# A change to a kernel

A Trainium2 kernel in raw Bass. Each change is traced through the code before it is run; then its result is given, and at the end why.

## The inputs

From the reference program:

~~~python
kernel_name = 'mk_flamingo_gated_d1_seqx_r2_8a8de3'
~~~

The reference program's inputs, by name, type and shape:

~~~text
x: float32 [8, 224, 2048]
ctx_1024: float32 [8, 750, 512]
mask_SxS2_ff0: float32 [224, 750]
g_xattn: float32 [1]
g_ffn: float32 [1]
L0_ffn_Wq: float32 [64, 2048]
L0_ffn_Wr: float32 [48, 64]
L0_ffn_aux_keys: float32 [512, 64]
L0_ffn_aux_values: float32 [512, 2048]
L0_ffn_Wvd: float32 [128, 2048]
L0_ffn_Wvu: float32 [2048, 128]
L0_ffn_Wu1: float32 [512, 2048]
L0_ffn_bu1: float32 [512]
L0_ffn_Wu2: float32 [1, 512]
L0_ffn_bu2: float32 [1]
L0_ffn_gate_w1: float32 []
L0_ffn_gate_bias: float32 []
L0_ffn_log_rel: float32 [512]
~~~

## The kernel

This version passes the check below. Parts that the changes do not touch are left out, as marked.

~~~python
from contextlib import ExitStack
import concourse.bass as bass
from concourse import mybir
ALU = mybir.AluOpType
ACT = mybir.ActivationFunctionType
AX = mybir.AxisListType
F32 = mybir.dt.float32
BF16 = mybir.dt.bfloat16
BATCH, SEQ, HID = 8, 224, 2048
CTX, CDIM = 750, 512
HEADS, KV = 32, 8
REP = HEADS // KV
D = HID // HEADS
HALF = SEQ // 2
NCH = 6
TC = CTX // NCH
GROUPS = BATCH * KV
NHALF = 2 * GROUPS
PAIRS = GROUPS // 2
PER_PAIR = 2 * 2 * REP
PAIRS_A_BATCH = PAIRS // BATCH
GW = REP * D
EPS = 1e-5
BOT, RDIM, NSLOT, TOPK, VB, F1 = 64, 48, 512, 8, 128, HID // 4
KC = HID // 128
FFN_TILES = 2 * BATCH
ROWS = BATCH * SEQ
TAU_LOW, TAU_HIGH, EARLY_EXIT = 0.5, 2.0, 0.05
ARENA = 19280
STAGE_SLOTS = 3
V2_TURNS = {(0, 3): range(0, 2), (1, 0): range(2, 5), (1, 1): range(5, 8)}
GATE_EXP = 11
GATE_BASE = 19
def high(ap):
    return ap.bitcast(BF16)[..., 1::2]
def flamingo_block(nc, x, k_t, v_rows, mask, g_x, av_t, wvd_t, w1_t, wq_t, wr, keys_t, log_rel, b1, w2, wvu_t, scalars, out):
    with ExitStack() as ctx:
        def sb(name, shape, dt=F32):
            return ctx.enter_context(nc.sbuf_tensor(name, shape, dt))
        def pb(name, shape):
            return ctx.enter_context(nc.psum_tensor(name, shape, F32))
        def sem(name):
            return ctx.enter_context(nc.semaphore(name))
        x_sb = sb("x_sb", [HALF, GROUPS * 2 * GW])
        ident = sb("ident", [128, 128])
        tanh_gx = sb("tanh_gx", [HALF, 1])
        stats = sb("stats", [HALF, 2, PAIRS, 6])
# ... lines 48 to 54 left out
        arena = sb("arena", [128, ARENA])
        used = {"attention": 0, "ffn": 0}
        def carve(phase, shape, dt=F32):
            words = 1
            for n in shape[1:]:
                words *= n
            words = words * (2 if dt == BF16 else 4) // 4
            at = used[phase]
            used[phase] = at + words
            assert used[phase] <= ARENA, (phase, used[phase])
            ap = arena[0:shape[0], at:at + words]
            ap = ap.bitcast(BF16) if dt == BF16 else ap
            if len(shape) == 3:
                ap = ap.rearrange("p (a b) -> p a b", a=shape[1])
            elif len(shape) == 4:
                ap = ap.rearrange("p (a b c) -> p a b c", a=shape[1], b=shape[2])
            elif len(shape) == 5:
                ap = ap.rearrange("p (a b c d) -> p a b c d", a=shape[1], b=shape[2], c=shape[3])
            return ap
        mask_sb = carve("attention", [HALF, 2, CTX])
        k_raw = carve("attention", [128, 2, CTX])
        k_hi = carve("attention", [128, 2, CTX], BF16)
        k_lo = carve("attention", [128, 2, CTX], BF16)
        v_raw = carve("attention", [TC, 2, NCH, D])
        v_hi = carve("attention", [TC, 2, NCH, D + 1], BF16)
        v_lo = carve("attention", [TC, 2, NCH, D], BF16)
        q_rows = carve("attention", [HALF, 2, REP, 2, D])
        q_t = carve("attention", [128, 2, REP * HALF], BF16)
        s_sb = carve("attention", [HALF, 4, CTX])
        row_max = carve("attention", [HALF, 4, 1])
        p_sb = carve("attention", [TC, 4, NCH * HALF])
        p_lo = carve("attention", [TC, 4, NCH * HALF], BF16)
        r_den = carve("attention", [HALF, 2, REP])
        w1_hi = carve("ffn", [128, KC, F1], BF16)
        w1_lo = carve("ffn", [128, KC, F1], BF16)
        wq_cat = carve("ffn", [128, KC, 2 * BOT], BF16)
        h_rows = carve("ffn", [HALF, 2, 2 * GW])
        h_hi = carve("ffn", [128, 4, 4, HALF], BF16)
        h_lo = carve("ffn", [128, 4, 4, HALF], BF16)
        keys_aug = carve("ffn", [128, NSLOT])
        rk_aug = carve("ffn", [128, NSLOT])
        v2 = carve("ffn", [128, 4, VB])
        b1_rows = carve("ffn", [HALF, F1])
        w2_rows = carve("ffn", [HALF, F1])
        stage_at = used["ffn"]
        z_all = carve("ffn", [128, 2 * BATCH * HALF])
# ... lines 101 to 110 left out
        z_cur = arena[:, HID:HID + 2 * HALF].rearrange("p (h c) -> p h c", h=2)
        assert used["attention"] <= stage_at
        stage = arena[:, stage_at:stage_at + 2 * 4 * F1].rearrange("p (s k n) -> p s k n", s=2, k=4)
        slots = arena[:, stage_at:stage_at + STAGE_SLOTS * (2 * NSLOT + 2 * VB)].rearrange("p (s n) -> p s n", s=STAGE_SLOTS)
# ... lines 115 to 136 left out
        psum = pb("psum", [128, 8, 512])
        score_ps = psum[:, 0:4, :].rearrange("p (s c) n -> p s c n", s=2)
        tr_ps = psum[:, 4:6, :]
        mix_ps = psum[:, 6:8, :]
        consts_set = sem("consts_set")
        ident_ready = sem("ident_ready")
        paddings_set = sem("paddings_set")
        gx_loaded = sem("gx_loaded")
        gx_tanh = sem("gx_tanh")
        x_first = [sem(f"x_first{i}") for i in range(PAIRS_A_BATCH)]
        x_next = sem("x_next")
        mask_loaded = sem("mask_loaded")
        norm_summed = sem("norm_summed")
        meanvar_done = sem("meanvar_done")
        window_copied = sem("window_copied")
        rstd_done = sem("rstd_done")
        veps_done = sem("veps_done")
        norm_set = sem("norm_set")
        k_loaded = [sem("k_loaded0"), sem("k_loaded1")]
        v_loaded = [sem("v_loaded0"), sem("v_loaded1")]
        k_hi_done = sem("k_hi_done")
        k_split = sem("k_split")
        v_hi_done = sem("v_hi_done")
        v_split = sem("v_split")
        q_staged = sem("q_staged")
        q_turned = sem("q_turned")
        q_hi_done = sem("q_hi_done")
        q_split = sem("q_split")
        scored = sem("scored")
        wait_over = sem("wait_over")
        maxed = sem("maxed")
        shifted_v = sem("shifted_v")
        shifted_a = sem("shifted_a")
        turned = sem("turned")
        exped = sem("exped")
        p_split = sem("p_split")
        mixed = sem("mixed")
        den_done = sem("den_done")
        x_added = sem("x_added")
        out_stored = sem("out_stored")
        stage_loaded = [sem("stage_loaded0"), sem("stage_loaded1")]
        weights_loaded = sem("weights_loaded")
        rows_loaded = sem("rows_loaded")
        rel_loaded = sem("rel_loaded")
        v2_loaded = [sem(f"v2_loaded{i}") for i in range(STAGE_SLOTS)]
        v2_ready = sem("v2_ready")
# ... lines 183 to 229 left out
        def shifts_on_act(k):
            return k % 2 == 1
        def sweep(eng, step, ahead=None):
            for k in range(-8, 0):
                step(0, k, False)
            parts = ((0, PAIRS - 1),) if ahead is None else ((0, PAIRS - PAIRS_A_BATCH), (PAIRS - PAIRS_A_BATCH, PAIRS - 1))
            for first, end in parts:
                with eng.Fori(first, end) as pair:
                    for k in range(PER_PAIR):
                        if ahead is not None and end == PAIRS - PAIRS_A_BATCH:
                            ahead(pair, k)
                        step(pair, k, False)
            for k in range(PER_PAIR + 2):
                step(PAIRS - 1, k, True)
        def sweep_tiles(eng, step):
            for i in (-1, 0, 1):
                step(0, i)
            with eng.Fori(1, BATCH - 1) as b:
                for i in range(2):
                    step(b, i)
            for i in range(4):
                step(BATCH - 1, i)
        def in_range(b, i):
            return not isinstance(b, int) or 0 <= 2 * b + i < FFN_TILES
        def from_tile(b, i, first):
            return not isinstance(b, int) or 2 * b + i >= first
        def rows_of(b, i):
            flat = x_sb[:, bass.ds(b * (2 * HID) + i // 2 * (2 * HID), 2 * HID)]
            return flat.rearrange("p (g h c) -> p g h c", g=KV, h=2)[:, :, i % 2, :]
        def count(pair, per_pair, local):
            return pair * per_pair + local
        def pair_of_x(pair):
            return x_sb[:, bass.ds(pair * (4 * GW), 4 * GW)]
        def x_rows(pair):
            return x[bass.ds(pair, 1)].rearrange("o p n -> (o p) n")
        @block.sync
        def _(sp):
            for i in (0, 2):
                sp.dma_start(pair_of_x(i), x_rows(i)).then_inc(x_first[i], 16)
            def load(pair, u):
                g = count(pair, 2, u)
                for part in range(2):
                    sp.dma_start(k_raw[D * part:D * part + D, u, :], k_t[bass.ds(g, 1)].rearrange("o d t -> (o d) t")).then_inc(k_loaded[u], 16)
                sp.dma_start(v_raw[:, u], v_rows[bass.ds(g, 1)].rearrange("o p (c d) -> (o p) c d", c=NCH)).then_inc(v_loaded[u], 16)
            load(0, 0)
            load(0, 1)
            sp.dma_start(pair_of_x(PAIRS_A_BATCH), x_rows(PAIRS_A_BATCH)).then_inc(x_next, 16)
            for i in range(2):
                sp.dma_start(stage[:, i], w1_t[i]).then_inc(stage_loaded[i], 16)
            for dst, src in ((wr_t[0:BOT], wr), (scal, scalars)):
                sp.dma_start(dst[:], src).then_inc(small_loaded, 16)
            for first, end in ((1, PAIRS - PAIRS_A_BATCH), (PAIRS - PAIRS_A_BATCH, PAIRS)):
                with sp.Fori(first, end) as pair:
                    if end < PAIRS:
                        sp.wait_ge(x_next, count(pair, 16, 0))
                        sp.dma_start(pair_of_x(pair + PAIRS_A_BATCH), x_rows(pair + PAIRS_A_BATCH)).then_inc(x_next, 16)
                    for u in range(2):
                        sp.wait_ge(k_split, count(pair, 2, u - 1))
                        sp.wait_ge(v_split, count(pair, 2, u - 1))
                        load(pair, u)
            sp.wait_ge(x_added, NHALF)
            sp.dma_start(keys_aug[0:BOT, :], keys_t).then_inc(weights_loaded, 16)
            sp.dma_start(wq_raw, wq_t).then_inc(weights_loaded, 16)
            sp.dma_start(b1_rows, b1).then_inc(rows_loaded, 16)
            sp.dma_start(w2_rows, w2).then_inc(rows_loaded, 16)
            for i in range(2, 4):
                sp.wait_ge(w1_split, i - 1)
                sp.dma_start(stage[:, i % 2], w1_t[i]).then_inc(stage_loaded[i % 2], 16)
            sp.wait_ge(pads_set, 1)
            sp.dma_start(keys_aug[BOT:BOT + 1, :], log_rel).then_inc(rel_loaded, 16)
            sp.dma_start(rk_aug[BOT:BOT + 1, :], log_rel).then_inc(rel_loaded, 16)
            sp.wait_ge(w1_split, 4)
            for i in range(KC // 2):
                if i >= STAGE_SLOTS:
                    sp.wait_ge(v2_piece, i - STAGE_SLOTS + 1)
                slot = i % STAGE_SLOTS
# ... lines 306 to 309 left out
            with sp.Fori(0, BATCH) as b:
                sp.wait_ge(y_done, b * 2 + 2)
                sp.dma_start(out[bass.ds(b, 1)].rearrange("o p g h c -> (o p) (g h c)"),
                             x_sb[:, bass.ds(b * (2 * HID), 2 * HID)]).then_inc(out_stored, 16)
            sp.wait_ge(out_stored, 16 * BATCH)
        @block.gpsimd
        def _(pool):
            pool.memset(ident[:, :], 0.0).then_inc(consts_set, 1)
            pool.wait_ge(consts_set, 1)
            pool.affine_select(out=ident[:, :], in_=ident[:, :], compare_op=ALU.not_equal, fill=1.0,
                               base=0, pattern=[[-1, 128]], channel_multiplier=1).then_inc(ident_ready, 1)
            pool.memset(minus_half[:, :], -0.5).then_inc(consts_set, 1)
            pool.wait_ge(consts_set, 2)
            def root(pair):
                pool.wait_ge(veps_done, count(pair, 1, 2))
                pool.tensor_tensor(rstd[:, :], veps[:, :], minus_half[:, :], ALU.pow).then_inc(rstd_done, 1)
            root(-1)
            def step(pair, k, last):
                n = k + 2
                if n >= 0 and not (last and n >= PER_PAIR):
                    pool.wait_ge(exped, count(pair, 16, n + 1))
                    pool.tensor_tensor(p_lo[:, n % 4, :], p_sb[:, n % 4, :], high(p_sb[:, n % 4, :]),
                                       ALU.subtract).then_inc(p_split, 1)
                if k in (-7, 2, 10):
                    g = (k + 7) // 8 if k > 0 else 0
                    if not (last and g >= 2):
                        pool.wait_ge(v_hi_done, count(pair, 2, g + 1))
                        pool.tensor_tensor(v_lo[:, g % 2], v_raw[:, g % 2], v_hi[:, g % 2, :, 0:D],
                                           ALU.subtract).then_inc(v_split, 1)
            sweep(pool, step, lambda pair, k: root(pair) if k == 7 else None)
            pool.memset(half2[:, :], -0.5).then_inc(consts_set, 1)
            pool.memset(ones[:, :], 1.0).then_inc(ones_set, 1)
            pool.wait_ge(consts_set, 3)
            def norm(b, i):
                if in_range(b, i + 1):
                    pool.wait_ge(ve2_done, count(b, 2, i + 2))
                    if from_tile(b, i, 0):
                        pool.wait_ge(h_staged, count(b, 8, 4 * i + 4))
                    pool.tensor_tensor(rs2[:, :], ve2[:, :], half2[:, :], ALU.pow).then_inc(rs2_done, 1)
            sweep_tiles(pool, norm)
        @block.scalar
        def _(act):
            act.dma_start(tanh_gx[:, :], g_x).then_inc(gx_loaded, 16)
            for i in (1, 3):
                act.dma_start(pair_of_x(i), x_rows(i)).then_inc(x_first[i], 16)
            act.dma_start(mask_sb[:, :, :], mask).then_inc(mask_loaded, 16)
            act.wait_ge(gx_loaded, 16)
            act.activation(tanh_gx[:, :], tanh_gx[:, :], ACT.Tanh).then_inc(gx_tanh, 1)
            def step(pair, k, last):
                h = {-7: 0, -3: 1}.get(k, (k - 2) // 4 + 2 if k >= 0 and k % 4 == 3 else None)
                if h is not None and not (last and h >= 4):
                    act.wait_ge(q_turned, count(pair, 4, h + 1))
                    act.activation(q_t[:, h % 2, :], mix_ps[:, (h + 1) % 2, 0:REP * HALF], ACT.Copy).then_inc(q_hi_done, 1)
                if k in (-8, 1, 9):
                    g = (k + 7) // 8 if k > 0 else 0
                    if not (last and g >= 2):
                        u = g % 2
                        act.wait_ge(k_loaded[u], count(pair, 32, 32 * (g // 2 + 1)))
                        if k > 0:
                            act.wait_ge(scored, count(pair, 16, 8 * g - 8))
                        act.activation(k_hi[:, u, :], k_raw[:, u, :], ACT.Copy).then_inc(k_hi_done, 1)
                        act.wait_ge(v_loaded[u], count(pair, 16, 16 * (g // 2 + 1)))
                        if k > 0:
                            act.wait_ge(mixed, count(pair, 4, 2 * g - 2))
                        if k < 0:
                            act.wait_ge(paddings_set, 1)
                        act.activation(v_hi[:, u, :, 0:D], v_raw[:, u], ACT.Copy).then_inc(v_hi_done, 1)
                n = k + 3
                if shifts_on_act(n) and n >= 0 and not (last and n >= PER_PAIR):
                    act.wait_ge(maxed, count(pair, 16, n + 1))
                    act.activation(s_sb[:, n % 4, :], s_sb[:, n % 4, :], ACT.Identity, bias=row_max[:, n % 4, :],
                                   scale=-1.0).then_inc(shifted_a, 1)
                n = k + 2
                if n >= 0 and not (last and n >= PER_PAIR):
                    act.wait_ge(turned, count(pair, 16, n + 1))
                    act.activation(p_sb[:, n % 4, :].rearrange("p (a c) -> p a c", a=2),
                                   tr_ps[0:TC, :, 0:NCH // 2 * HALF], ACT.Exp,
                                   scale=-1.0 if shifts_on_act(n) else 1.0).then_inc(exped, 1)
            sweep(act, step)
            act.wait_ge(x_added, NHALF)
            for i in range(4):
                act.wait_ge(stage_loaded[i % 2], 16 * (1 + i // 2))
                act.activation(w1_hi[:, 4 * i:4 * i + 4, :], stage[:, i % 2], ACT.Copy).then_inc(w1_hi_done, 1)
                if i == 1:
                    act.wait_ge(weights_loaded, 32)
                    act.activation(wq_cat[:, :, 0:BOT], wq_raw, ACT.Copy).then_inc(wq_hi_done, 1)
                    act.wait_ge(rk_summed, 1)
                    act.wait_ge(pads_set, 1)
                    act.activation(keys_aug[0:BOT, :], keys_aug[0:BOT, :], ACT.Copy, scale=float(BOT) ** -0.5).then_inc(tables_ready, 1)
                    act.activation(rk_aug[0:RDIM, :], psum[0:RDIM, 5, :], ACT.Copy, scale=float(RDIM) ** -0.5).then_inc(tables_ready, 1)
            def ffn(b, i):
                for j in range(4):
                    if in_range(b, i + 1):
# ... lines 403 to 405 left out
                        act.activation(h_hi[:, j], psum[:, j % 2, 0:4 * HALF].rearrange("p (k n) -> p k n", k=4),
                                       ACT.Copy).then_inc(h_hi_done, 1)
                    if in_range(b, i - 1) and j == 0:
                        act.wait_ge(rq_summed, count(b, 2, i))
                        act.activation(rq_aug[0:RDIM, :], psum[0:RDIM, 5, 0:HALF], ACT.Copy).then_inc(rq_ready, 1)
                    if in_range(b, i - 2) and j == 1:
                        act.wait_ge(z_summed, count(b, 2, i - 1))
                        act.activation(z_all[:, bass.ds(b * (2 * HALF) + (i - 2) * HALF, HALF)],
                                       psum[:, 6, 0:HALF], ACT.Copy).then_inc(z_ready, 1)
                    if isinstance(b, int) and 2 * b + i == 1 and j == 1:
                        act.wait_ge(v2_piece, KC // 2)
                        act.activation(v2, psum[:, 6, :].rearrange("p (m n) -> p m n", m=4), ACT.Copy).then_inc(v2_ready, 1)
                    if in_range(b, i - 1) and j == 3:
                        act.wait_ge(selected, count(b, 2, i))
                        act.activation(w_rows, logits, ACT.Exp, bias=neg_top[:, :], accum_out=w_sum[:, :]).then_inc(weighed, 1)
                        act.wait_ge(w_turned, count(b, 2, i))
                        act.activation(w_t, psum[:, 6, 0:4 * HALF].rearrange("p (m n) -> p m n", m=4), ACT.Copy).then_inc(w_t_ready, 1)
                if in_range(b, i):
                    act.wait_ge(quarter_summed, count(b, 8, 4 * i + 4))
                    act.activation(q_tmp, psum[BOT:2 * BOT, 3, 0:HALF], ACT.Copy).then_inc(q_half, 1)
                    act.wait_ge(preact_done, count(b, 2, i + 1))
                    act.activation(g_rows, g_rows, ACT.Gelu_apprx_tanh).then_inc(gelu_done, 1)
# ... lines 428 to 437 left out
            def base(b, i):
                at = count(b, 2 * HALF, i * HALF)
                if not isinstance(b, int) or b > 0:
                    act.wait_ge(aux_summed, b * 2 + i - 1)
                act.activation(z_cur[:, i, :], z_all[:, bass.ds(at, HALF)], ACT.Copy).then_inc(z_copied, 1)
                act.activation(rows_of(b, i), rows_of(b, i), ACT.Identity, bias=gate[:, 9, bass.ds(b * 2 + i, 1)],
                               scale=gate[:, 8, bass.ds(b * 2 + i, 1)]).then_inc(base_done, 1)
            for i in range(2):
                base(0, i)
            with act.Fori(1, BATCH) as b:
                for i in range(2):
                    base(b, i)
        @block.tensor
        def _(pe):
            pe.wait_ge(ident_ready, 1)
            def turn_q(pair, h):
                pe.wait_ge(q_staged, count(pair, 4, h + 1))
                if not isinstance(pair, int) or 4 * pair + h >= 3:
                    pe.wait_ge(x_added, count(pair, 4, h - 2))
                for r in range(REP):
                    mm = pe.transpose(mix_ps[:, (h + 1) % 2, r * HALF:(r + 1) * HALF],
                                      q_rows[:, h % 2, r].rearrange("p a d -> p (a d)"), ident[0:HALF, 0:HALF])
                mm.then_inc(q_turned, 1)
            def score(pair, n):
                h, u = n // 4, n // 8 % 2
                if n % 8 == 0:
                    pe.wait_ge(k_split, count(pair, 2, n // 8 + 1))
                if n % 4 == 0:
                    pe.wait_ge(q_split, count(pair, 4, h + 1))
                if not isinstance(pair, int) or n >= 2:
                    pe.wait_ge(maxed, count(pair, 16, n - 1))
                q = q_t[:, h % 2, (n % 4) * HALF:(n % 4 + 1) * HALF]
                for i, part in enumerate((k_hi, k_lo)):
                    for c in range(2):
                        mm = pe.matmul(score_ps[0:HALF, n % 2, c, 0:CTX // 2], q,
                                       part[:, u, c * (CTX // 2):(c + 1) * (CTX // 2)], start=(i == 0), stop=(i == 1))
                mm.then_inc(scored, 1)
            def turn(pair, n):
                if shifts_on_act(n):
                    pe.wait_ge(shifted_a, count(pair, 8, n // 2 + 1))
                else:
                    pe.wait_ge(shifted_v, count(pair, 8, n // 2 + 1))
                if not isinstance(pair, int) or n >= 1:
                    pe.wait_ge(exped, count(pair, 16, n))
                for c in range(NCH):
                    at = c % 3 * HALF
                    mm = pe.transpose(tr_ps[0:TC, c // 3, at:at + HALF], s_sb[:, n % 4, c * TC:(c + 1) * TC],
                                      ident[0:HALF, 0:HALF])
                mm.then_inc(turned, 1)
            def mix(pair, n, last):
                h, u = n // 4, n // 8 % 2
                if n % 8 == 0:
                    pe.wait_ge(v_split, count(pair, 2, n // 8 + 1))
                if n % 4 == 0 and not (last and h + 1 >= 4):
                    pe.wait_ge(q_split, count(pair, 4, h + 2))
                pe.wait_ge(p_split, count(pair, 16, n + 1))
                at = n % 4 * (D + 1)
                for c in range(NCH):
                    hi = high(p_sb[:, n % 4, c * HALF:(c + 1) * HALF])
                    lo = p_lo[:, n % 4, c * HALF:(c + 1) * HALF]
                    pe.matmul(mix_ps[0:HALF, h % 2, at:at + D + 1], hi, v_hi[:, u, c, :],
                              start=(c == 0), stop=False, skip_group_check=True)
                    pe.matmul(mix_ps[0:HALF, h % 2, at:at + D], hi, v_lo[:, u, c, :],
                              start=False, stop=False, skip_group_check=True)
                    mm = pe.matmul(mix_ps[0:HALF, h % 2, at:at + D + 1], lo, v_hi[:, u, c, :],
                                   start=False, stop=(c == NCH - 1), skip_group_check=True)
                if n % 4 == 3:
                    mm.then_inc(mixed, 1)
            def step(pair, k, last):
                n = k + 4
                if n >= 0 and not (last and n >= PER_PAIR):
                    score(pair, n)
                h = {-7: 0, -6: 1}.get(k, k // 4 + 2 if k >= 0 and k % 4 == 2 else None)
                if h is not None and not (last and h >= 4):
                    turn_q(pair, h)
                n = k + 2
                if n >= 0 and not (last and n >= PER_PAIR):
                    turn(pair, n)
                if k >= 0 and not (last and k >= PER_PAIR):
                    mix(pair, k, last)
            sweep(pe, step)
            pe.wait_ge(x_added, NHALF)
            pe.wait_ge(weights_loaded, 32)
            pe.wait_ge(small_loaded, 32)
            pe.matmul(psum[0:RDIM, 5, :], wr_t[0:BOT, :], keys_aug[0:BOT, :], start=True, stop=True).then_inc(rk_summed, 1)
            def sum_v2(pieces):
                for i in pieces:
                    pe.wait_ge(v2_loaded[i % STAGE_SLOTS], 32 * (1 + i // STAGE_SLOTS))
                    for kk in range(2):
                        for m in range(4):
                            mm = pe.matmul(psum[:, 6, m * 128:(m + 1) * 128], av_stage[:, i % STAGE_SLOTS, kk, m * 128:(m + 1) * 128],
                                           wvd_stage[:, i % STAGE_SLOTS, kk, :], start=(i == 0 and kk == 0 and m == 0),
                                           stop=(i == KC // 2 - 1 and kk == 1), skip_group_check=True)
                    mm.then_inc(v2_piece, 1)
            def turn_h(b, i, j):
                pe.wait_ge(h_staged, count(b, 8, 4 * i + j + 1))
                if from_tile(b, i, 1) or j >= 2:
                    pe.wait_ge(h_split, count(b, 8, 4 * i + j - 1))
                for k in range(4):
                    mm = pe.transpose(psum[:, j % 2, k * HALF:(k + 1) * HALF],
                                      h_rows[:, j % 2, k * 128:(k + 1) * 128], ident[0:HALF, 0:HALF])
                mm.then_inc(h_turned, 1)
            def sum_quarter(b, i, j):
                pe.wait_ge(h_split, count(b, 8, 4 * i + j + 1))
# ... lines 542 to 554 left out
                for kk in range(4):
                    k = 4 * j + kk
                    for n, h in enumerate((h_hi, h_lo)):
                        mm = pe.matmul(psum[:, 3, 0:HALF], wq_cat[:, k, :], h[:, j, kk, :], start=(k == 0 and n == 0),
                                       stop=(k == KC - 1 and n == 1))
                mm.then_inc(quarter_summed, 1)
            def ffn(b, i):
                for j in range(4):
# ... lines 563 to 568 left out
                    if in_range(b, i - 1) and j == 0:
                        pe.wait_ge(q_ready, count(b, 2, i))
                        if from_tile(b, i, 2):
                            pe.wait_ge(selected, count(b, 2, i - 1))
                        pe.matmul(psum[0:RDIM, 5, 0:HALF], wr_t[:, :], q_aug, start=True, stop=True).then_inc(rq_summed, 1)
                    if in_range(b, i - 2) and j == 0:
                        pe.wait_ge(w_t_ready, count(b, 2, i - 1))
                        if isinstance(b, int):
                            pe.wait_ge(v2_ready, 1)
                        for m in range(4):
                            mm = pe.matmul(psum[:, 6, 0:HALF], v2[:, m, :], w_t[:, m, :], start=(m == 0), stop=(m == 3))
                        mm.then_inc(z_summed, 1)
                    if in_range(b, i - 1) and j == 1:
                        pe.wait_ge(rq_ready, count(b, 2, i))
# ... lines 583 to 585 left out
                        pe.matmul(psum[0:HALF, 4, :], rq_aug, rk_aug, start=True, stop=True)
                        pe.matmul(psum[0:HALF, 5, :], q_aug, keys_aug, start=True, stop=True).then_inc(routed, 1)
                    if in_range(b, i - 1) and j == 3:
                        pe.wait_ge(weighed, count(b, 2, i))
# ... lines 590 to 593 left out
                        for m in range(4):
                            mm = pe.transpose(psum[:, 6, m * HALF:(m + 1) * HALF], w_rows[:, m * 128:(m + 1) * 128],
                                              ident[0:HALF, 0:HALF])
                        mm.then_inc(w_turned, 1)
            pe.wait_ge(paddings_set, 2)
            sweep_tiles(pe, ffn)
            pe.wait_ge(gate_v, 2)
            pe.wait_ge(ones_set, 1)
            pe.matmul(psum[0:HALF, 0, 0:1], ones[:, :], gate[:, 2, 0:1], start=True, stop=True).then_inc(mean_summed, 1)
            pe.wait_ge(gate_v, GATE_BASE)
            pe.wait_ge(wvu_loaded, 16)
            def aux(b, i):
                pe.wait_ge(z_copied, b * 2 + i + 1)
                if not isinstance(b, int) or b > 0:
                    pe.wait_ge(y_done, b * 2 + i - 1)
                for n in range(4):
                    mm = pe.matmul(psum[0:HALF, 4 * i + n, :], z_cur[:, i, :], wvu[:, n * 512:(n + 1) * 512], start=True, stop=True)
                mm.then_inc(aux_summed, 1)
            for i in range(2):
                aux(0, i)
# ... lines 614 to 617 left out
        def _(dve):
            def wait_alone(s, value):
                dve.wait_ge(s, value)
                dve.sem_inc(wait_over, 1)
            dve.memset(v_hi[:, :, :, :], 1.0).then_inc(paddings_set, 1)
            dve.memset(wr_t[BOT:128, :], 0.0).then_inc(paddings_set, 1)
            def norm_stats(pair, h):
                groups = pair_of_x(pair).rearrange("p (g h c) -> p g h c", g=2, h=2)
                dve.bn_stats(stats[:, h, bass.ds(pair, 1), :].rearrange("p o n -> p (o n)"), groups[:, :, h, :]).then_inc(norm_summed, 1)
            def norm_mean(pair):
                dve.wait_ge(norm_summed, count(pair, 2, 2 * PAIRS_A_BATCH + 2))
                dve.tensor_copy(window[:, :, :, :], stats[:, :, bass.ds(pair + 1, PAIRS_A_BATCH), :]).then_inc(window_copied, 1)
                wait_alone(window_copied, count(pair, 1, 2))
                for h in range(2):
                    dve.bn_aggr(meanvar[:, h, :], window[:, h, :, :]).then_inc(meanvar_done, 1)
            def norm_eps(pair):
                dve.wait_ge(meanvar_done, count(pair, 2, 4))
                dve.tensor_scalar(veps[:, :], meanvar[:, :, 1], EPS, None, ALU.add).then_inc(veps_done, 1)
                dve.tensor_copy(ln_mean[:, bass.ds(pair + PAIRS_A_BATCH, 1), :].rearrange("p o h -> p (o h)"), meanvar[:, :, 0]).then_inc(norm_set, 1)
            def norm_scale(pair):
                dve.wait_ge(rstd_done, count(pair, 1, 2))
                dve.tensor_scalar(ln_scale[:, bass.ds(pair + PAIRS_A_BATCH, 1), :].rearrange("p o h -> p (o h)"), rstd[:, :],
                                  float(D) ** -0.5, None, ALU.mult).then_inc(norm_set, 1)
            for i in range(PAIRS_A_BATCH):
                dve.wait_ge(x_first[i], 16)
# ... lines 643 to 648 left out
            def ahead(pair, k):
                if k == 0:
                    dve.wait_ge(x_next, count(pair, 16, 16))
                    norm_stats(pair + PAIRS_A_BATCH, 0)
                elif k == 4:
                    norm_stats(pair + PAIRS_A_BATCH, 1)
                elif k == 6:
                    norm_mean(pair)
                    norm_eps(pair)
                elif k == 9:
                    norm_scale(pair)
                    dve.wait_ge(norm_set, count(pair, 2, 4))
            dve.wait_ge(mask_loaded, 16)
            dve.wait_ge(gx_tanh, 1)
            def stage_q(pair, h):
                if not isinstance(pair, int) or h >= 2:
                    dve.wait_ge(q_turned, count(pair, 4, h - 1))
                slot = (pair + h // 4) // PAIRS_A_BATCH * PAIRS_A_BATCH + PAIRS_A_BATCH - 1
                at = count(pair, 4 * GW, h * GW)
                mcol = ln_mean[:, :, :].rearrange("p a h -> p (a h)")[:, bass.ds(slot * 2 + h % 2, 1)]
                scol = ln_scale[:, :, :].rearrange("p a h -> p (a h)")[:, bass.ds(slot * 2 + h % 2, 1)]
                dve.tensor_scalar(q_rows[:, h % 2], x_sb[:, bass.ds(at, GW)].rearrange("p (r d) -> p r d", r=REP).unsqueeze(2).broadcast_to([HALF, REP, 2, D]),
                                  mcol, scol, ALU.subtract, ALU.mult).then_inc(q_staged, 1)
            def add_mix(pair, h):
                o = mix_ps[0:HALF, h % 2, 0:REP * (D + 1)].rearrange("p (r e) -> p r e", r=REP)
                dve.wait_ge(mixed, count(pair, 4, h + 1))
                dve.reciprocal(r_den[:, 0, :], o[:, :, D]).then_inc(den_done, 1)
                dve.wait_ge(den_done, count(pair, 8, 2 * h + 1))
                dve.tensor_scalar(r_den[:, 1, :], r_den[:, 0, :], tanh_gx[:, 0:1], None, ALU.mult).then_inc(den_done, 1)
                dve.wait_ge(den_done, count(pair, 8, 2 * h + 2))
                for r in range(REP):
                    xs = x_sb[:, bass.ds(count(pair, 4 * GW, h * GW + r * D), D)]
                    ins = dve.scalar_tensor_tensor(xs, o[:, r, 0:D], r_den[:, 1, r:r + 1], xs, ALU.mult, ALU.add)
                ins.then_inc(x_added, 1)
            def step(pair, k, last):
                h = {-8: 0, -7: 1}.get(k, k // 4 + 2 if k >= 0 and k % 4 == 1 else None)
                if h is not None and not (last and h >= 4):
                    stage_q(pair, h)
                h = {-6: 0, -3: 1}.get(k, (k - 2) // 4 + 2 if k >= 0 and k % 4 == 3 else None)
                if h is not None and not (last and h >= 4):
                    dve.wait_ge(q_hi_done, count(pair, 4, h + 1))
                    dve.tensor_tensor(q_t[D:2 * D, h % 2, :], mix_ps[D:2 * D, (h + 1) % 2, 0:REP * HALF],
                                      q_t[D:2 * D, h % 2, :], ALU.subtract).then_inc(q_split, 1)
                if k in (-8, 2, 10):
                    g = (k + 7) // 8 if k > 0 else 0
                    if not (last and g >= 2):
                        dve.wait_ge(k_hi_done, count(pair, 2, g + 1))
                        dve.tensor_tensor(k_lo[:, g % 2, :], k_raw[:, g % 2, :], k_hi[:, g % 2, :],
                                          ALU.subtract).then_inc(k_split, 1)
                n = k + 4
                if n >= 0 and not (last and n >= PER_PAIR):
                    wait_alone(scored, count(pair, 16, n + 1))
                    dve.tensor_tensor_reduce(
                        s_sb[:, n % 4, :].rearrange("p (a c) -> p a c", a=2), score_ps[0:HALF, n % 2, :, 0:CTX // 2],
                        mask_sb[:, n // 4 % 2, :].rearrange("p (a c) -> p a c", a=2), 1.0, -3.4e38,
                        ALU.add, ALU.max, row_max[:, n % 4, :]).then_inc(maxed, 1)
                n = k + 3
                if not shifts_on_act(n) and n >= 0 and not (last and n >= PER_PAIR):
                    dve.wait_ge(maxed, count(pair, 16, n + 1))
                    dve.tensor_scalar(s_sb[:, n % 4, :], s_sb[:, n % 4, :], row_max[:, n % 4, :], None,
                                      ALU.subtract).then_inc(shifted_v, 1)
                if k >= 0 and k % 4 == 3:
                    add_mix(pair, k // 4) if not (last and k >= PER_PAIR) else None
            sweep(dve, step, ahead)
            dve.wait_ge(x_added, NHALF)
            dve.memset(keys_aug[BOT:128, :], 0.0)
            dve.memset(rk_aug[:, :], 0.0).then_inc(pads_set, 1)
            def split_w1(i):
                dve.wait_ge(w1_hi_done, i + 1)
                dve.tensor_tensor(w1_lo[:, 4 * i:4 * i + 4, :], stage[:, i % 2], w1_hi[:, 4 * i:4 * i + 4, :],
                                  ALU.subtract).then_inc(w1_split, 1)
            def stats_of(b, i):
                rows = rows_of(b, i)
# ... lines 722 to 726 left out
                dve.wait_ge(mv2_done, count(b, 2, i + 1))
                dve.tensor_scalar(ve2[:, :], mv2[:, 1:2], EPS, None, ALU.add).then_inc(ve2_done, 1)
                dve.tensor_copy(mean_all[:, bass.ds(b * 2 + i, 1)], mv2[:, 0:1])
                dve.tensor_copy(var_all[:, bass.ds(b * 2 + i, 1)], mv2[:, 1:2])
                dve.wait_ge(rs2_done, count(b, 2, i + 1))
                dve.tensor_copy(rstd_all[:, bass.ds(b * 2 + i, 1)], rs2[:, :])
            def stage_h(b, i, j):
                rows = rows_of(b, i)
                if from_tile(b, i, 1) or j >= 2:
                    dve.wait_ge(h_turned, count(b, 8, 4 * i + j - 1))
                dve.tensor_scalar(h_rows[:, j % 2, :].rearrange("p (g c) -> p g c", g=2), rows[:, 2 * j:2 * j + 2, :],
                                  mv2[:, 0:1], rs2[:, :], ALU.subtract, ALU.mult).then_inc(h_staged, 1)
            def ffn(b, i):
                first = isinstance(b, int) and i < 0
                if first:
# ... lines 742 to 744 left out
                    dve.wait_ge(wq_hi_done, 1)
                    dve.tensor_tensor(wq_cat[:, :, BOT:2 * BOT], wq_raw, wq_cat[:, :, 0:BOT], ALU.subtract).then_inc(wq_split, 1)
                    dve.wait_ge(wq_split, 1)
                    stage_h(b, 0, 0)
                    stage_h(b, 0, 1)
                for j in range(4):
                    if in_range(b, i + 1):
                        dve.wait_ge(h_hi_done, count(b, 8, 4 * (i + 1) + j + 1))
                        dve.tensor_tensor(h_lo[:, j], psum[:, j % 2, 0:4 * HALF].rearrange("p (k n) -> p k n", k=4), h_hi[:, j],
                                          ALU.subtract).then_inc(h_split, 1)
                        if j < 2:
                            stage_h(b, i + 1, j + 2)
# ... lines 757 to 775 left out
                    if in_range(b, i - 1) and j == 2:
# ... lines 777 to 787 left out
                        dve.wait_ge(logits_done, count(b, 2, i))
                        dve.tensor_reduce(neg_top[:, :], logits, AX.X, ALU.max, negate=True).then_inc(selected, 1)
                    if in_range(b, i - 1) and j == 3:
                        dve.wait_ge(weighed, count(b, 2, i))
                        dve.tensor_copy(wsum_all[:, bass.ds(b * 2 + i - 1, 1)], w_sum[:, :])
                if in_range(b, i):
                    dve.wait_ge(q_half, count(b, 2, i + 1))
                    dve.tensor_tensor(q_aug[0:BOT, :], psum[0:BOT, 3, 0:HALF], q_tmp, ALU.add).then_inc(q_ready, 1)
                    if isinstance(b, int) and 2 * b + i == 0:
                        dve.wait_ge(rows_loaded, 32)
                    dve.tensor_tensor(g_rows, psum[0:HALF, 2 if i % 2 == 0 else 7, :], b1_rows, ALU.add).then_inc(preact_done, 1)
            sweep_tiles(dve, ffn)
            steps = [0]
            def gate_step(ins):
                steps[0] += 1
                ins.then_inc(gate_v, 1)
                dve.wait_ge(gate_v, steps[0])
# ... lines 805 to 838 left out
            def finish(b, i):
                rows = rows_of(b, i)
                dve.wait_ge(base_done, b * 2 + i + 1)
                dve.wait_ge(aux_summed, b * 2 + i + 1)
                for n in range(4):
                    part = rows[:, 2 * n:2 * n + 2, :]
                    ins = dve.scalar_tensor_tensor(part, psum[0:HALF, 4 * i + n, :].rearrange("p (g c) -> p g c", g=2),
                                                   gate[:, 10, bass.ds(b * 2 + i, 1)], part, ALU.mult, ALU.add)
                ins.then_inc(y_done, 1)
# ... lines 848 to 850 left out
_OUT = (BATCH, SEQ, HID)
def kernel(**inputs):
# ... lines 853 to 879 left out
    for name, v in laid.items():
        v = _np.ascontiguousarray(v)
        arrays[f"in_{name}"] = v
        args.append(nc.dram_tensor(f"in_{name}", v.shape, _mybir.dt.from_np(v.dtype), kind="ExternalInput").ap())
    o = nc.dram_tensor("out_0", (BATCH, HALF, KV, 2, GW), F32, kind="ExternalOutput").ap()
    flamingo_block(nc, *args, o)
    r = _run(nc, [arrays], core_ids=[0])
    got = r.results[0]["out_0"].reshape(BATCH, HALF, KV, 2, GW).transpose(0, 3, 1, 2, 4).reshape(_OUT)
    return _np.ascontiguousarray(got)
~~~

## The check

Each version is built for the chip and then run in the instruction-level simulator with its race detector on. The run must end, and the outputs must be finite and agree with the reference within bounds. A version can fail by a data race, a semaphore race, a deadlock, NaN or inf, wrong values, a read of memory that it has not written, or a refusal by the build. The simulator fills memory that was never written with NaN and refuses most reads of bytes that still belong to an earlier tile. The race detector takes semaphore waits and drains, with what follows from them, as order. Queue order serves between TensorE's matmuls and transposes, except in the row-tile case below; on another engine it does not order a compute instruction's write after an earlier compute instruction's read, whatever the distance. It also counts as data races, when nothing orders them, two engines on one PSUM bank and 32-partition quadrant, reads included; two matmuls from different row tiles of one tiling mode into one bank and quadrant; and two Pool instructions in which different Q7 cores both read or both write the same 16 partitions, the cores being counted from each operand's start partition. A wait on an engine's compute instruction covers its earlier compute instructions. Most reads of SBUF or PSUM bytes last written under another tensor's name are refused, padding included.

## Change 1, to the kernel above

~~~diff
--- before.py
+++ after.py
@@ -73,13 +73,11 @@
             return ap
         mask_sb = carve("attention", [HALF, 2, CTX])
         k_raw = carve("attention", [128, 2, CTX])
-        k_hi = carve("attention", [128, 2, CTX], BF16)
-        k_lo = carve("attention", [128, 2, CTX], BF16)
         v_raw = carve("attention", [TC, 2, NCH, D])
         v_hi = carve("attention", [TC, 2, NCH, D + 1], BF16)
         v_lo = carve("attention", [TC, 2, NCH, D], BF16)
-        q_rows = carve("attention", [HALF, 2, REP, 2, D])
-        q_t = carve("attention", [128, 2, REP * HALF], BF16)
+        q_rows = carve("attention", [HALF, 2, REP, D])
+        q_t = carve("attention", [128, 2, REP * HALF])
         s_sb = carve("attention", [HALF, 4, CTX])
         row_max = carve("attention", [HALF, 4, 1])
         p_sb = carve("attention", [TC, 4, NCH * HALF])
@@ -154,14 +152,11 @@
         norm_set = sem("norm_set")
         k_loaded = [sem("k_loaded0"), sem("k_loaded1")]
         v_loaded = [sem("v_loaded0"), sem("v_loaded1")]
-        k_hi_done = sem("k_hi_done")
-        k_split = sem("k_split")
         v_hi_done = sem("v_hi_done")
         v_split = sem("v_split")
         q_staged = sem("q_staged")
         q_turned = sem("q_turned")
-        q_hi_done = sem("q_hi_done")
-        q_split = sem("q_split")
+        q_copied = sem("q_copied")
         scored = sem("scored")
         wait_over = sem("wait_over")
         maxed = sem("maxed")
@@ -284,7 +279,7 @@
                         sp.wait_ge(x_next, count(pair, 16, 0))
                         sp.dma_start(pair_of_x(pair + PAIRS_A_BATCH), x_rows(pair + PAIRS_A_BATCH)).then_inc(x_next, 16)
                     for u in range(2):
-                        sp.wait_ge(k_split, count(pair, 2, u - 1))
+                        sp.wait_ge(scored, count(pair, 16, 8 * u - 8))
                         sp.wait_ge(v_split, count(pair, 2, u - 1))
                         load(pair, u)
             sp.wait_ge(x_added, NHALF)
@@ -359,15 +354,11 @@
                 h = {-7: 0, -3: 1}.get(k, (k - 2) // 4 + 2 if k >= 0 and k % 4 == 3 else None)
                 if h is not None and not (last and h >= 4):
                     act.wait_ge(q_turned, count(pair, 4, h + 1))
-                    act.activation(q_t[:, h % 2, :], mix_ps[:, (h + 1) % 2, 0:REP * HALF], ACT.Copy).then_inc(q_hi_done, 1)
+                    act.activation(q_t[:, h % 2, :], mix_ps[:, (h + 1) % 2, 0:REP * HALF], ACT.Copy).then_inc(q_copied, 1)
                 if k in (-8, 1, 9):
                     g = (k + 7) // 8 if k > 0 else 0
                     if not (last and g >= 2):
                         u = g % 2
-                        act.wait_ge(k_loaded[u], count(pair, 32, 32 * (g // 2 + 1)))
-                        if k > 0:
-                            act.wait_ge(scored, count(pair, 16, 8 * g - 8))
-                        act.activation(k_hi[:, u, :], k_raw[:, u, :], ACT.Copy).then_inc(k_hi_done, 1)
                         act.wait_ge(v_loaded[u], count(pair, 16, 16 * (g // 2 + 1)))
                         if k > 0:
                             act.wait_ge(mixed, count(pair, 4, 2 * g - 2))
@@ -456,21 +447,20 @@
                     pe.wait_ge(x_added, count(pair, 4, h - 2))
                 for r in range(REP):
                     mm = pe.transpose(mix_ps[:, (h + 1) % 2, r * HALF:(r + 1) * HALF],
-                                      q_rows[:, h % 2, r].rearrange("p a d -> p (a d)"), ident[0:HALF, 0:HALF])
+                                      q_rows[:, h % 2, r].unsqueeze(1).broadcast_to([HALF, 2, D]), ident[0:HALF, 0:HALF])
                 mm.then_inc(q_turned, 1)
             def score(pair, n):
                 h, u = n // 4, n // 8 % 2
                 if n % 8 == 0:
-                    pe.wait_ge(k_split, count(pair, 2, n // 8 + 1))
+                    pe.wait_ge(k_loaded[u], count(pair, 32, 32))
                 if n % 4 == 0:
-                    pe.wait_ge(q_split, count(pair, 4, h + 1))
+                    pe.wait_ge(q_copied, count(pair, 4, h + 1))
                 if not isinstance(pair, int) or n >= 2:
                     pe.wait_ge(maxed, count(pair, 16, n - 1))
-                q = q_t[:, h % 2, (n % 4) * HALF:(n % 4 + 1) * HALF]
-                for i, part in enumerate((k_hi, k_lo)):
-                    for c in range(2):
-                        mm = pe.matmul(score_ps[0:HALF, n % 2, c, 0:CTX // 2], q,
-                                       part[:, u, c * (CTX // 2):(c + 1) * (CTX // 2)], start=(i == 0), stop=(i == 1))
+                for c in range(2):
+                    mm = pe.matmul(score_ps[0:HALF, n % 2, c, 0:CTX // 2],
+                                   q_t[c * D:(c + 1) * D, h % 2, (n % 4) * HALF:(n % 4 + 1) * HALF],
+                                   k_raw[c * D:(c + 1) * D, u, c * (CTX // 2):(c + 1) * (CTX // 2)], start=True, stop=True)
                 mm.then_inc(scored, 1)
             def turn(pair, n):
                 if shifts_on_act(n):
@@ -489,7 +479,7 @@
                 if n % 8 == 0:
                     pe.wait_ge(v_split, count(pair, 2, n // 8 + 1))
                 if n % 4 == 0 and not (last and h + 1 >= 4):
-                    pe.wait_ge(q_split, count(pair, 4, h + 2))
+                    pe.wait_ge(q_copied, count(pair, 4, h + 2))
                 pe.wait_ge(p_split, count(pair, 16, n + 1))
                 at = n % 4 * (D + 1)
                 for c in range(NCH):
@@ -667,7 +657,7 @@
                 at = count(pair, 4 * GW, h * GW)
                 mcol = ln_mean[:, :, :].rearrange("p a h -> p (a h)")[:, bass.ds(slot * 2 + h % 2, 1)]
                 scol = ln_scale[:, :, :].rearrange("p a h -> p (a h)")[:, bass.ds(slot * 2 + h % 2, 1)]
-                dve.tensor_scalar(q_rows[:, h % 2], x_sb[:, bass.ds(at, GW)].rearrange("p (r d) -> p r d", r=REP).unsqueeze(2).broadcast_to([HALF, REP, 2, D]),
+                dve.tensor_scalar(q_rows[:, h % 2], x_sb[:, bass.ds(at, GW)].rearrange("p (r d) -> p r d", r=REP),
                                   mcol, scol, ALU.subtract, ALU.mult).then_inc(q_staged, 1)
             def add_mix(pair, h):
                 o = mix_ps[0:HALF, h % 2, 0:REP * (D + 1)].rearrange("p (r e) -> p r e", r=REP)
@@ -684,17 +674,6 @@
                 h = {-8: 0, -7: 1}.get(k, k // 4 + 2 if k >= 0 and k % 4 == 1 else None)
                 if h is not None and not (last and h >= 4):
                     stage_q(pair, h)
-                h = {-6: 0, -3: 1}.get(k, (k - 2) // 4 + 2 if k >= 0 and k % 4 == 3 else None)
-                if h is not None and not (last and h >= 4):
-                    dve.wait_ge(q_hi_done, count(pair, 4, h + 1))
-                    dve.tensor_tensor(q_t[D:2 * D, h % 2, :], mix_ps[D:2 * D, (h + 1) % 2, 0:REP * HALF],
-                                      q_t[D:2 * D, h % 2, :], ALU.subtract).then_inc(q_split, 1)
-                if k in (-8, 2, 10):
-                    g = (k + 7) // 8 if k > 0 else 0
-                    if not (last and g >= 2):
-                        dve.wait_ge(k_hi_done, count(pair, 2, g + 1))
-                        dve.tensor_tensor(k_lo[:, g % 2, :], k_raw[:, g % 2, :], k_hi[:, g % 2, :],
-                                          ALU.subtract).then_inc(k_split, 1)
                 n = k + 4
                 if n >= 0 and not (last and n >= PER_PAIR):
                     wait_alone(scored, count(pair, 16, n + 1))
~~~

### Trace

1. The diff, in order.
 - Carves: `k_hi`, `k_lo` go; `q_rows` loses its doubled axis; `q_t` becomes fp32.
 - Semaphores: `k_hi_done`, `k_split`, `q_hi_done`, `q_split` go; `q_copied` is new.
 - SP: the reload of K waits `scored` in place of `k_split`.
 - ACT: the Q copy increments `q_copied`; the K copy and its two waits go.
 - PE: `turn_q` reads a step-0 broadcast of `q_rows`; `score` waits `k_loaded[u]` and `q_copied`, and runs two fp32 matmuls with K=64 per row, from `q_t` and `k_raw` halves at partitions 0 and 64; `mix` waits `q_copied`.
 - DVE: `stage_q` writes undoubled rows; the Q and K low-part subtractions go.

2. Space. In words: `k_hi` and `k_lo` free 750 each, `q_rows` goes from 1024 to 512, `q_t` from 448 to 896. The attention phase shrinks, so `assert used["attention"] <= stage_at` still holds, and the early `stage` loads stay clear of it.

3. Mathematics. Does each half hold what the matmul needs? `load` writes the same K to partitions 0-63 and 64-127. The transpose of `[112, 2, 64]` with step 0 puts Q on partitions 0-63 and again on 64-127. Matmul c multiplies one copy of Q by one copy of K over columns 375c to 375c+374. That is the full product in fp32, with no missing low part. Values agree once the operands have arrived.

4. Operands. The free dimension is 375, under 512; start partitions 0 and 64 are legal row tiles; both operands are fp32. The transpose input has 128 free elements and 112 partitions, for an output `[128, 112]`. The broadcast is a free-dimension step of 0, and partitions still come from dim 0. The Trainium skill does not say how the builder treats a three-dimensional stationary operand, so a small doubt about a refusal remains.

5. Do the row tiles collide in PSUM? `score_ps[.., n % 2, c]` is bank 2*(n%2)+c: for n=0 banks 0 and 1, for n=1 banks 2 and 3. Bank parity equals c, so each bank sees only one of the two row tiles during attention. No two row tiles of this pair share a bank. The increment sits on the c=1 matmul; the Trainium skill's TensorE page states that matmuls complete in program order, so `scored` covers c=0 too.

6. Q buffers. The copy of half h into `q_t[h % 2]` must follow the scores of h-2. `turn_q(2)` is issued at k=2, after `score` n=6, so `q_turned` >= 3 covers n=0..3. The last halves follow the same offset. `mix` of half h writes bank h%2 of `mix_ps`, which last held Q of h+1; it waits `q_copied` >= 4*pair+h+2, exactly that copy. `q_rows` is rewritten after `q_turned` >= 4*pair+h-1, which is half h-2's transpose. DVE no longer reads Q from PSUM, so the removed `q_split` has no remaining consumer beyond those now on `q_copied`.

7. Reload of K, write after read. `load(pair, u)` waits `scored` >= 16*pair+8*u-8. For pair 1: u=0 waits 8, which is scores n=0..7, the readers of slot 0; u=1 waits 16, the readers of slot 1. For pair 31: 488 and 496, the same positions. The overwrite is ordered after the reads. V is still guarded by `v_split`.

8. Arrival of K, read after write. Which trips does the new wait serve? The line is `pe.wait_ge(k_loaded[u], count(pair, 32, 32))`, under `if n % 8 == 0`. In `step`, `n = k + 4`, and `sweep` runs k from 0 to 15, so n runs from 4 to 19. The trips with n%8==0 are:
 - the prologue, k=-4, n=0, u=0: waits 32, the two loads of pair 0. Right.
 - k=4, n=8, u=1: waits 32*pair+32, the load of this pair. Right.
 - k=12, n=16, u=0: `n // 8 % 2` is 0 and the scores belong to the next pair. The needed value is 32*(pair+1)+32 = 32*pair+64, but the wait is 32*pair+32.
 The removed line had `n // 8 + 1`, giving 2*pair+3 at n=16, so it carried the crossing into the next pair; ACT's V wait still carries it with `g // 2 + 1`. The new line does not.

9. Does anything else order it? At pair 0, k=12, `k_loaded[0]` >= 32 was met before the first score. SP issues `load(1, 0)` after `scored` >= 8 and `v_split` >= 1, writing `k_raw[:, 0]`. PE then reads `k_raw[0:64, 0, 0:375]` and `k_raw[64:128, 0, 375:750]` for n=16. Its other waits there are `q_copied` and `maxed`, neither derived from the K load. ACT's wait on `v_loaded[0]` concerns a separate DMA, and the Trainium skill's DMA page says only a DMA's own completion semaphore shows its data landed. `k_loaded` has no other waiter. The DMA write and the PE read are unordered, on every schedule.

10. Consequences further on. At pair 1, n=16 waits 64 on `k_loaded[0]`; `load(2, 0)` may be issued after `scored` >= 24. Stale K would additionally give wrong scores. At the last pair `score` n=16 is skipped, so no deadlock arises: the wait is too low, never too high.

11. Left-out lines in `ffn`, `stats_of`, `sum_quarter` and `kernel` concern parts the change does not touch.

12. Forecast. The first fault is the unordered pair on `k_raw[:, 0]`, DMA of pair 1 against the score matmuls at pair 0, k=12, independent of timing. Wrong values come after it, and a refusal over the broadcast transpose is a lesser possibility. A data race is expected.

Verdict before the run: it fails with a data race (chance of passing: 3 in 100).

### Result

The version was refused by the build.

~~~text
AssertionError: matmul: the stationary operand (lhsT) lowers to [[19280, 112], [0, 2], [1, 64]], which must be a [K, M] pattern with exactly one free dimension (got 3 dims including the partition dim); slice or rearrange lhsT so its free dims merge (the compiler back end: "RHS AP can only have one free dimension")
  line 508, in _: sweep(pe, step)
  line 229, in sweep: step(0, k, False)
  line 502, in step: turn_q(pair, h)
  line 449, in turn_q: mm = pe.transpose(mix_ps[:, (h + 1) % 2, r * HALF:(r + 1) * HALF],
~~~

## Trying a fix

The build stops in the first `turn_q`, reached from the prologue of `sweep`. `pe.transpose` loads its input as the stationary operand; `unsqueeze(1).broadcast_to([HALF, 2, D])` lowers to 112 partitions of row 19280, then [0, 2] and [1, 64]. A step of 0 cannot merge with the 64 contiguous words, so two free dimensions remain where one is allowed. Step 4 only doubted this. The repair here supplies 128 contiguous words per row: `q_rows` is doubled again and written so by `stage_q`, which keeps the single transpose that fills both partition halves for the fp32 scores. Behind the refusal stands step 8's fault: `score` at n=16 waits 32*pair+32 on `k_loaded[0]`, where the next pair's K needs 32*pair+64. The added term must follow n // 16.

~~~diff
--- before.py
+++ after.py
@@ -77,5 +77,5 @@
         v_hi = carve("attention", [TC, 2, NCH, D + 1], BF16)
         v_lo = carve("attention", [TC, 2, NCH, D], BF16)
-        q_rows = carve("attention", [HALF, 2, REP, D])
+        q_rows = carve("attention", [HALF, 2, REP, 2, D])
         q_t = carve("attention", [128, 2, REP * HALF])
         s_sb = carve("attention", [HALF, 4, CTX])
@@ -448,10 +448,10 @@
                 for r in range(REP):
                     mm = pe.transpose(mix_ps[:, (h + 1) % 2, r * HALF:(r + 1) * HALF],
-                                      q_rows[:, h % 2, r].unsqueeze(1).broadcast_to([HALF, 2, D]), ident[0:HALF, 0:HALF])
+                                      q_rows[:, h % 2, r].rearrange("p a d -> p (a d)"), ident[0:HALF, 0:HALF])
                 mm.then_inc(q_turned, 1)
             def score(pair, n):
                 h, u = n // 4, n // 8 % 2
                 if n % 8 == 0:
-                    pe.wait_ge(k_loaded[u], count(pair, 32, 32))
+                    pe.wait_ge(k_loaded[u], count(pair, 32, 32 * (n // 16 + 1)))
                 if n % 4 == 0:
                     pe.wait_ge(q_copied, count(pair, 4, h + 1))
@@ -658,5 +658,5 @@
                 mcol = ln_mean[:, :, :].rearrange("p a h -> p (a h)")[:, bass.ds(slot * 2 + h % 2, 1)]
                 scol = ln_scale[:, :, :].rearrange("p a h -> p (a h)")[:, bass.ds(slot * 2 + h % 2, 1)]
-                dve.tensor_scalar(q_rows[:, h % 2], x_sb[:, bass.ds(at, GW)].rearrange("p (r d) -> p r d", r=REP),
+                dve.tensor_scalar(q_rows[:, h % 2], x_sb[:, bass.ds(at, GW)].rearrange("p (r d) -> p r d", r=REP).unsqueeze(2).broadcast_to([HALF, REP, 2, D]),
                                   mcol, scol, ALU.subtract, ALU.mult).then_inc(q_staged, 1)
             def add_mix(pair, h):
~~~

The transpose input again merges to one run of 128 words, the form that built before. The attention phase still shrinks, by 1052 words. The new wait gives 32, 32*pair+32 and 32*pair+64 at n=0, 8 and 16, ending at 1024, the total of 32 loads; SP issues each load after the matching scores, so no deadlock or semaphore race is expected. The remaining risk is the fp32 matmuls from two row tiles, whose banks differ. Chance of passing: 85 in 100.

The patched version passed the check.

The pass confirms that the doubled `q_rows`, flattened for the transpose, builds and that the outputs agree with the reference; the patched version was not run on a chip. It cures the refusal and gives up one part of the change, the undoubled `q_rows`, 512 words. The fp32 scores stay, and the K and Q splits stay removed. The new K wait was not tested alone, so the race it removes rests on the code.

## Why change 1 failed

The rule that decides the case comes from the message: lhsT must be `[K, M]` with exactly one free dimension. Two free dimensions with steps other than 0 merge where the outer step equals the inner step times the inner count. Before the change the two stored copies of Q lay 64 words apart, so `rearrange("p a d -> p (a d)")` gave one run of 128.

The K wait is a separate matter: no run showed its fault, since the build ended first. Before the change, `k_split` carried the crossing into the next pair.

On a chip. The build refuses this version, so no program exists and nothing reaches a chip.

The trace in hindsight. Step 4 went wrong. It named the "three-dimensional stationary operand", wrote that "a small doubt about a refusal remains", and did not work out the steps. The removed line flattened two stored copies, and the doubled axis kept in `q_rows` for it pointed to a need for one free dimension.

Step 12 then ranked the run-time race above a refusal, though the build comes before any run. The forecast of a data race as the first failure was wrong.

Steps 8 and 9 found a real defect by the code, and the patched version changes that line. One wording in step 9 is too strict, that only a DMA's own semaphore shows its landing: the DMA page also has a strongly ordered increment follow earlier writes of the same SDMA engine. That does not cover K here, since the V load's 125 partitions run on at most 5 engines and a K load's 64 on 16.

To carry over. When a change alters the access pattern of the stationary operand of a matmul or transpose, as a step-0 broadcast does, write out its [step, count] pairs and check that the free dimensions merge into one, since the build tests this before any race can show.
